# A change to a kernel

A Trainium2 kernel in Tile. Each change is traced through the code before it is run; then its result is given, and at the end why.

## The inputs

From the reference program:

~~~python
kernel_name = 'mk_hybrid_d1_jaxref_r4_aa5c6a'
~~~

The reference program's inputs, by name, type and shape:

~~~text
L0_attn_a_x: float32 [4, 1024, 256]
L0_attn_a_M_init: float32 [256, 256]
L0_attn_a_eta_w: float32 [256]
L0_attn_a_eta_b: float32 [1]
L0_attn_a_alpha_w: float32 [256]
L0_attn_a_alpha_b: float32 [1]
L0_attn_a_gate_w: float32 [256]
L0_attn_a_gate_b: float32 [1]
L0_attn_a_vg_w1: float32 [256, 256]
L0_attn_a_vg_w2: float32 [256, 256]
L0_attn_b_Wqkv: float32 [768, 256]
L0_attn_b_bqkv: float32 [768]
L0_attn_b_Wo: float32 [256, 256]
L0_attn_b_bo: float32 [256]
L0_ffn_gate_w: float32 [8, 256]
L0_ffn_w_gate: float32 [8, 256, 352]
L0_ffn_w_up: float32 [8, 256, 352]
L0_ffn_w_down: float32 [8, 352, 256]
L0_ffn_sw_gate: float32 [256, 352]
L0_ffn_sw_up: float32 [256, 352]
L0_ffn_sw_down: float32 [352, 256]
L0_ffn_shared_gate_w: float32 [1, 256]
~~~

## The kernel

This version passes the check below. Parts that the changes do not touch are left out, as marked.

~~~python
from contextlib import ExitStack, contextmanager, nullcontext
from itertools import chain
import numpy as np
import concourse.bass as bass
import concourse.tile as tile
from concourse import mybir
F32 = mybir.dt.float32
F16 = mybir.dt.float16
BF16 = mybir.dt.bfloat16
U32 = mybir.dt.uint32
I32 = mybir.dt.int32
AF = mybir.ActivationFunctionType
# ... lines 13 to 15 left out
B, S, D = 4, 1024, 256
NT = 8
EPS = 1e-5
NE, NI = 8, 352
CAP = 4096 + 160
RW = 2 * D + 2
SX = 2048.0
JC = ((0, 128), (128, 128), (256, 96))
def consts():
# ... lines 25 to 28 left out
    c["ones"] = np.ones((128, 128))
# ... lines 30 to 34 left out
    for tt in range(16):
        for b in range(4):
            sel5[32 * b + tt, tt, b] = 1
            sel5[32 * b + tt, tt, 4] = 1
    c["sel5"] = sel5.reshape(128, -1)
    selp = np.zeros((128, 16, 4))
    for tt in range(16):
        for b in range(4):
            selp[32 * b + 16 + tt, tt, b] = 1
# ... lines 44 to 52 left out
    c["own"] = (b_of[:, None] == np.arange(4)).astype(float)
    c["tri"] = (p[:, None] < p[None, :]).astype(float)
    c["i9"] = np.broadcast_to(np.arange(9.0), (128, 9))
    c["cap"] = np.broadcast_to(np.arange(9.0) * CAP, (128, 9))
    c["itile"] = np.broadcast_to(np.arange(80.0), (128, 80))
    c["pade"] = (p[:, None] // 16 == np.arange(8)).astype(float)
    c["prow"] = p[:, None].astype(float)
    c["padr"] = (p[:, None] % 16).astype(float)
    off, n = {}, 0
    for k, v in c.items():
        off[k] = (n, v.shape[1])
# ... lines 64 to 75 stand in the diff
    k.c = {n: cst[:, o : o + w] for n, (o, w) in COFF.items()}
    k.xr = [k.cp.tile([128, D], F32, name=f"xr{i}") for i in range(32)]
    return k
def psum(k, tag, bufs, name, half=False):
    if tag in RING and bufs > 1:
        k.turn[tag] = (k.turn.get(tag, -1) + 1) % bufs
# ... lines 82 to 88 stand in the diff
    for i, s in enumerate(srcs):
        st = pool.tile([128, 6], F32, tag=tag + "st", name=tag + "st")
        nc.vector.bn_stats(st, s)
        nc.vector.bn_aggr(mv[:, i], st)
    rs = pool.tile([128, n], F32, tag=tag + "rs", name=tag + "rs")
    ve = pool.tile([128, n], F32, tag=tag + "ve", name=tag + "ve")
    nm = pool.tile([128, n], F32, tag=tag + "nm", name=tag + "nm")
    nc.vector.tensor_scalar(ve, mv[:, :, 1], EPS, None, ALU.add)
    nc.gpsimd.tensor_tensor(rs, ve, k.mhalf[:, :n], ALU.pow)
    if scale != 1.0:
# ... lines 99 to 105 stand in the diff
        with tc.high_priority():
            r = next(gen, 0)
        if r == 0:
            return
        yield r
def phase_a(k):
    nc, tc, a, c = k.nc, k.tc, k.a, k.c
    with ExitStack() as es:
        p1 = es.enter_context(tc.tile_pool(name="a1", bufs=1))
        p2 = es.enter_context(tc.tile_pool(name="a2", bufs=2))
        p3 = es.enter_context(tc.tile_pool(name="a3", bufs=3))
        for tt in range(NT):
            for b in range(B):
                i = b * NT + tt
# ... lines 120 to 144 left out
        kmw = [p1.tile([128, B, 32], F32, name=f"kmw{i}") for i in range(NT)]
# ... lines 146 to 154 left out
        ems = [p1.tile([128, 256], F32, name=f"em{i}") for i in range(2)]
# ... lines 156 to 158 left out
        sc = p1.tile([128, 5], F32, name="sc")
        for t_ in (pst, sc):
# ... lines 161 to 163 left out
        nc.scalar.activation(sq, m0t, AF.Square, accum_out=n2p)
        n2b = p1.tile([128, 4], F32, name="n2b")
        nc.vector.tensor_copy(n2b, n2p.to_broadcast([128, 4]))
        pn = psum(k, "g", 2, "pn")
        nc.tensor.matmul(pn[:, :4], c["ones"], n2b, start=True, stop=True)
        n2 = p1.tile([128, 4], F32, name="n2")
        nc.vector.tensor_copy(n2, pn[:, :4])
        def prologue(tt):
            yield
            tiles = [k.xr[b * NT + tt] for b in range(B)]
            xh = [p2.tile([128, D], F32, tag=f"xh{b}", name=f"xh{b}", bufs=1) for b in range(B)]
            mv, rs = layernorm(k, p2, tiles, xh, "a")
            ss = p2.tile([128, B], F32, name="ss")
            nc.vector.tensor_tensor(ss, rs, rs, ALU.mult)
# ... lines 178 to 180 left out
            nc.gpsimd.tensor_tensor(rn, ss, k.mhalf[:, :B], ALU.pow)
            kw = kmw[tt]
            cmb = c["cm"][:, None, :].to_broadcast([128, B, 2])
            t0 = 2 * tt
# ... lines 185 to 187 left out
            pk = psum(k, "g", 2, "pk")
            for b in range(B):
                nc.tensor.matmul(pk[32 * b : 32 * b + 32, :256], kw[:, b], xh[b], start=True, stop=True, tile_position=(0, 32 * b))
            km = p2.tile([128, 256], F32, name="km", bufs=1)
            nc.vector.tensor_copy(km, pk[:, :256])
            yield
            xa = p2.tile([128, 2, B, 132], F32, name="xa")
            for kc in range(2):
                pt = psum(k, "g", 2, "pt")
# ... lines 197 to 202 stand in the diff
                nc.tensor.transpose(pz[:, kc * 128 : (kc + 1) * 128], km[:, kc * 128 : (kc + 1) * 128], c["ident"])
            nc.scalar.copy(zkw, pz[:, :256].rearrange("p (k r) -> p k r", k=2))
            zk4 = zkw.rearrange("p k (b i) -> p k b i", i=32)
            for kc in range(2):
                nc.vector.tensor_copy(xa[:, kc, :, 128:130], zk4[:, kc, :, 16 + t0 : 18 + t0])
                nc.vector.tensor_copy(xa[:, kc, :, 130:132], zk4[:, kc, :, t0 : t0 + 2])
                nc.vector.tensor_copy(kt[:, kc, :, t0 : t0 + 2], zk4[:, kc, :, t0 : t0 + 2])
            yield
            pm = psum(k, "g", 2, "pm")
            for kc in range(2):
                nc.tensor.matmul(pm[:, :256], zkw[:, kc], m0t[:, kc], start=kc == 0, stop=kc == 1)
# ... lines 214 to 219 stand in the diff
                for kc in range(2):
                    nc.tensor.matmul(pg[32 * b : 32 * b + 32, :132], kt[:, kc, b], xa[:, kc, b], start=kc == 0, stop=kc == 1, tile_position=(0, 32 * b))
            ge = p2.tile([128, 132], F32, name="ge")
            nc.vector.tensor_copy(ge, pg[:, :132])
            gb = p2.tile([128, 2, B, 64], F32, name="gb")
            gz = p2.tile([128, 2, 2, B], F32, name="gz")
            ts = p2.tile([128, 2], F32, name="ts")
            tj = p2.tile([128, 64], F32, name="tj")
            yy = p2.tile([128, 2, 4, 5], F32, name="yy")
            for ci in range(2):
                t = t0 + ci
                nc.gpsimd.tensor_tensor(gb[:, ci], ge[:, None, ci * 64 : ci * 64 + 64].to_broadcast([128, B, 64]), low[:, t, :, None].to_broadcast([128, B, 64]), ALU.mult)
                for j in range(2):
                    nc.vector.tensor_scalar(gz[:, ci, j], low[:, t], ge[:, 128 + 2 * j + ci : 129 + 2 * j + ci], None, ALU.mult)
                nc.scalar.activation(tj, ge[:, ci * 64 : ci * 64 + 64], AF.Tanh, bias=brow, scale=0.5, accum_out=ts[:, ci : ci + 1])
# ... lines 235 to 240 stand in the diff
            nc.tensor.matmul(pc[:, 0:32].rearrange("p (i f) -> p i f", f=4), c["ones"], yv[:, :, 0:4], start=True, stop=True)
            nc.tensor.matmul(pc[:, 32:40], c["bones"], yv[:, :, 4], start=True, stop=True)
            cf = p2.tile([128, 2, 4, 5], F32, name="cf")
            nc.vector.tensor_copy(cf[:, :, :, 0:4], pc[:, 0:32].rearrange("p (c i f) -> p c i f", f=4, i=4))
            nc.vector.tensor_copy(cf[:, :, :, 4], pc[:, 32:40].rearrange("p (c i) -> p c i", i=4))
            gt = p2.tile([128, 2, 5], F32, name="gt")
            nc.scalar.activation(gt, cf[:, :, 2], AF.Tanh, bias=bia[:, 2:3], scale=0.5)
            nc.vector.tensor_scalar(gt, gt, 0.5, 0.5, ALU.mult, ALU.add)
            cB = p2.tile([128, 2, 5], F32, name="cB")
            cA = p2.tile([128, 2, 5], F32, name="cA")
            nc.vector.tensor_scalar(cB, cf[:, :, 0], 0.1 / 64, 0.1, ALU.mult, ALU.add)
            nc.vector.tensor_tensor(cB, cB, gt, ALU.mult)
            nc.vector.tensor_scalar(cA, cf[:, :, 1], 0.25 / 64, -0.25, ALU.mult, ALU.add)
            nc.vector.tensor_tensor(cA, cA, gt, ALU.mult)
            nc.vector.tensor_scalar(cA, cA, 1.0, None, ALU.add)
            cAA = p2.tile([128, 2, 5], F32, name="cAA")
            cAB = p2.tile([128, 2], F32, name="cAB")
            cBB = p2.tile([128, 2], F32, name="cBB")
            nc.vector.tensor_tensor(cAA, cA, cA, ALU.mult)
            nc.vector.scalar_tensor_tensor(cAB, cA[:, :, 4], 2.0, cB[:, :, 4], ALU.mult, ALU.mult)
            nc.vector.tensor_tensor(cBB, cB[:, :, 4], cB[:, :, 4], ALU.mult)
            nc.vector.tensor_tensor(cBB, cBB, cf[:, :, 3, 4], ALU.mult)
            bs = p2.tile([128, 2], F32, name="bs")
            nc.vector.tensor_tensor(bs, sel5[:, t0 : t0 + 2, 4], cB[:, :, 4], ALU.mult)
            yield
            mx = p2.tile([128, 2, B, 128], F32, name="mx")
            for m in range(2):
                px = psum(k, "g", 2, "px")
# ... lines 269 to 277 stand in the diff
            wd4 = wd.rearrange("p k (b i) -> p k b i", i=32)
            g4 = g_.rearrange("p k (b i) -> p k b i", i=32)
            em, emn = ems[t % 2], ems[(t + 1) % 2]
            if t == 0:
                nc.vector.tensor_copy(em, mz)
# ... lines 283 to 289 stand in the diff
            else:
                pu = psum(k, "s", 1, "pu")
                tm = p2.tile([128, 2, B, 64], F32, name="tm", bufs=1)
                for b in range(B):
                    nc.scalar.activation(tm[:, :, b], mx[:, :, b, cs], AF.Copy, scale=pst[:, b : b + 1])
                for m in range(2):
# ... lines 296 to 301 stand in the diff
            sb = sc[:, 0:4, None].to_broadcast([128, B, 64])
            for m in range(2):
                for kc in range(2):
                    nc.tensor.matmul(ph[:, m * 256 : (m + 1) * 256], w1t[:, kc, m * 128 : (m + 1) * 128], uu[:, kc], start=kc == 0, stop=kc == 1)
            for m in range(2):
                nc.vector.tensor_tensor(hh[:, m], ph[:, m * 256 : (m + 1) * 256].rearrange("p (b t) -> p b t", b=B), sb, ALU.mult)
                nc.scalar.activation(th[:, m], hh[:, m], AF.Tanh, scale=0.5)
                nc.vector.scalar_tensor_tensor(st[:, m, :, cs], th[:, m], 1.0, hh[:, m], ALU.add, ALU.mult)
                if t < 15:
                    nc.vector.tensor_reduce(wd4[:, m, :, t], st[:, m, :, cs], AX.X, ALU.add)
            for m in range(2):
# ... lines 313 to 319 stand in the diff
            nc.vector.tensor_tensor(g4[:, 1, :, t], gz[:, ci, 1], sc[:, 0:4], ALU.mult)
            nc.vector.tensor_tensor(g4[:, 0, :, t], gp, sc[:, 0:4], ALU.mult)
            pe = psum(k, "e", 1, "pe")
            nc.tensor.matmul(pe[:, 256:512], g_[:, 1], em, start=True, stop=True)
            nc.tensor.matmul(pe[:, 0:256], g_[:, 0], em, start=True, stop=False)
            po = p2.tile([128, 1], F32, name="po")
            nc.vector.tensor_tensor(po, pst[:, 4:5], sc[:, 4:5], ALU.mult)
            vv = p2.tile([128, 256], F32, name="vv", bufs=1)
            nc.vector.scalar_tensor_tensor(vv, v0, po, pe[:, 256:512], ALU.mult, ALU.add)
            rf = p2.tile([128, 1], F32, name="rf")
            nc.vector.tensor_tensor(rf, cA[:, ci, 4:5], sc[:, 4:5], ALU.mult)
# ... lines 331 to 344 stand in the diff
            nc.scalar.activation(ej, pe[:, 0:256], AF.Square, accum_out=dots[:, 1:2])
            nc.vector.scalar_tensor_tensor(dj, pe[:, 0:256], 1.0, vv, ALU.mult, ALU.mult, accum_out=dots[:, 0:1])
            nc.vector.tensor_tensor(pst, pst, sc, ALU.mult)
            nc.vector.tensor_tensor(pst, pst, cA[:, ci], ALU.mult)
            nc.vector.tensor_tensor(n2, n2, cAA[:, ci, 0:4], ALU.mult)
            dx = p2.tile([128, 2], F32, name="dx")
            nc.vector.tensor_tensor(dx[:, 0:1], dots[:, 0:1], cAB[:, ci : ci + 1], ALU.mult)
# ... lines 352 to 372 stand in the diff
                nc.tensor.matmul(pf[:, 0:256], st[:, 1, b], w2h[:, 1], start=False, stop=False)
                for m in range(2):
# ... lines 375 to 399 stand in the diff
    nc, a, c = k.nc, k.a, k.c
    f = k.f = Ffn()
    cp = k.cp
    f.wgu8 = cp.tile([128, 2, 2, 2, NI], F16, name="wgu8")
    f.wd8 = cp.tile([128, 3, 2, D], F16, name="wd8")
    f.dgu = k.dp.tile([NE, 128, 8 * NI], F16, name="dgu")
    f.dd = k.dp.tile([NE, 128, 6 * D], F16, name="dd")
# ... lines 407 to 412 left out
    nc.vector.tensor_copy(f.one, c["ones"])
    def scales(amax, isc, n, tag):
# ... lines 415 to 422 left out
        sc = stage.tile([128, n], F32, tag=tag + "sc", name=tag + "sc")
        nc.vector.tensor_scalar(sc, sb.bitcast(F32), 2.0**14, None, ALU.mult)
        return sc
    f.z = cp.tile([128, RW], F16, name="zrow")
    nc.gpsimd.memset(f.z, 0.0)
    nc.gpsimd.memset(f.z[:, 2 * D :].bitcast(I32), NONE)
# ... lines 429 to 434 left out
    rs = scales(ra, f.rsc, 2, "r")
    f.wr = cp.tile([128, 2, 2, 9], F16, name="wr")
    for lo_, hi_, j in ((0, 8, 0), (8, 9, 1)):
        nc.vector.tensor_scalar(f.wr[:, :, 0, lo_:hi_], rw[:, :, lo_:hi_], rs[:, j : j + 1], None, ALU.mult)
        nc.vector.scalar_tensor_tensor(f.wr[:, :, 1, lo_:hi_], rw[:, :, lo_:hi_], rs[:, j : j + 1], f.wr[:, :, 0, lo_:hi_], ALU.mult, ALU.subtract)
    nc.vector.tensor_scalar(f.rsc[:, 0:1], f.rsc[:, 0:1], 1 / SX, None, ALU.mult)
    nc.vector.tensor_scalar(f.rsc[:, 1:2], f.rsc[:, 1:2], 0.5 / SX, None, ALU.mult)
    f.tg = cp.tile([128, 9], F32, name="tg")
    f.ty = cp.tile([128, 9], F32, name="ty")
    def outscales(es):
        nc.vector.tensor_scalar(f.tg[:, es], f.isc[:, es, 0], 0.5 / SX, None, ALU.mult)
        nc.vector.scalar_tensor_tensor(f.ty[:, es], f.isc[:, es, 0], 2.0**31, f.isc[:, es, 1], ALU.mult, ALU.mult)
        nc.vector.tensor_tensor(f.ty[:, es], f.ty[:, es], f.isc[:, es, 2], ALU.mult)
    for e in (8, 0, 1, 2, 3, 4, 5, 6, 7):
# ... lines 449 to 452 left out
        rawd = stage.tile([128, 3, D], F32, tag="rawd", name="rawd", bufs=1)
# ... lines 454 to 459 left out
        sc = scales(am, f.isc[:, e], 3, "e")
# ... lines 461 to 463 left out
        else:
            wgu = stage.tile([128, 2, 2, 2, NI], F16, tag="wgu", name="wgu", bufs=1)
            wd = stage.tile([128, 3, 2, D], F16, tag="wd", name="wd", bufs=1)
# ... lines 467 to 470 left out
        ):
            nc.scalar.activation(r_, r_, AF.Copy, scale=sc[:, j : j + 1])
            nc.scalar.copy(hi, r_)
# ... lines 474 to 481 left out
def ffn_load(k, pool):
# ... lines 483 to 492 left out
    for j in range(3):
        for h in range(2):
            t_ = f.wd[j, h] = pool.tile([128, NE, D], F16, name=f"wd{n}")
            nc.sync.dma_start(t_, f.dd.rearrange("e p (n o) -> p e n o", o=D)[:, :, n])
# ... lines 497 to 499 left out
class Grp:
    def __init__(self, k, name, n):
# ... lines 502 to 505 left out
        rows = NE * CAP + self.unused * 128
        self.buf = k.dp.tile([rows, RW], F16, name=f"buf{name}")
        self.ys = k.dp.tile([2 * n * 128, D], F32, name=f"ys{name}")
# ... lines 509 to 514 left out
    def _nodep(self, k, ins):
        for q in self.scat:
            k.tc.declare_no_dep(ins.ins, q, reason="rows are distinct")
        self.scat.append(ins.ins.name)
class Gates:
    def __init__(self, k, name):
        self.w = k.cp.tile([128, 32, 2], F32, name=f"w{name}")
        self.sg = k.cp.tile([128, 32], F32, name=f"sg{name}")
def ffn_front(k, p, gates, j0, gs, tiles):
    nc, c, f = k.nc, k.c, k.f
# ... lines 525 to 541 stand in the diff
        ops = [(0, 0, 0), (0, 0, 1), (1, 1, 0), (1, 1, 1), (2, 0, 0), (3, 1, 0)]
        for m, (q, kc, h) in enumerate(ops):
            nc.tensor.matmul(o, xt[:, q, i * 128 : (i + 1) * 128], f.wr[:, kc, h], start=m == 0, stop=m == 5)
    ls = p.tile([128, n, 9], F32, tag="fls", name="fls")
    nc.vector.tensor_copy(ls, pl[:, : n * 9].rearrange("p (i e) -> p i e", e=9))
    mx = p.tile([128, n, 8], F32, tag="fmx", name="fmx")
    ix = p.tile([128, n, 8], U32, tag="fix", name="fix")
    for i in range(n):
        nc.vector.max(mx[:, i], ls[:, i, 0:8])
        nc.vector.max_index(ix[:, i], mx[:, i], ls[:, i, 0:8])
# ... lines 552 to 558 left out
    pp = psum(k, *k.ft, "pp")
# ... lines 560 to 571 left out
    slot = p.tile([128, n, 2], U32, tag="fslot", name="fslot")
    nc.vector.tensor_copy(slot, sl)
    for q in range(2):
        for i in range(n):
# ... lines 576 to 580 left out
            g._nodep(k, nc.gpsimd.indirect_dma_start(g.buf[:, :], bass.IndirectOffsetOnAxis(ap=slot[:, i, q : q + 1], axis=0), xs[i], None))
    d = p.tile([128, n], F32, tag="fd", name="fd")
    nc.vector.tensor_tensor(d, mx[:, :, 1], mx[:, :, 0], ALU.subtract)
    nc.scalar.activation(d, d, AF.Exp, scale=f.rsc[:, 0:1])
    d1 = p.tile([128, n], F32, tag="fd1", name="fd1")
    nc.vector.tensor_scalar(d1, d, 1.0, None, ALU.add)
    nc.vector.reciprocal(gates.w[:, j0 : j0 + n, 0], d1)
    nc.vector.tensor_tensor(gates.w[:, j0 : j0 + n, 1], d, gates.w[:, j0 : j0 + n, 0], ALU.mult)
    sg = gates.sg[:, j0 : j0 + n]
    nc.scalar.activation(sg, ls[:, :, 8], AF.Tanh, scale=f.rsc[:, 1:2])
# ... lines 591 to 593 left out
def ffn_shared(k, p, xt, sgs, tiles):
    nc, f = k.nc, k.f
    n = len(tiles)
# ... lines 597 to 599 left out
    for j, (j0, jw) in enumerate(JC):
        th = p.tile([128, 512], F32, tag="sth", name="sth", bufs=1)
        h32 = p.tile([128, 512], F32, tag="sh32", name="sh32")
        for g in range(2):
            pg = psum(k, *k.fs, f"sg{g}")
            for m, (kc, q, h) in enumerate(ops):
                nc.tensor.matmul(pg[:jw, :W], f.wgu8[:, kc, g, h, j0 : j0 + jw], xt[:, q], start=m == 0, stop=m == 5)
            if g == 0:
                nc.scalar.activation(th[:jw, :W], pg[:jw, :W], AF.Tanh, scale=f.tg[:jw, 8:9])
# ... lines 609 to 613 left out
        nc.scalar.copy(h16[:jw, 0, :W], h32[:jw, :W])
        k.lo.tensor_tensor(h16[:jw, 1, :W], h32[:jw, :W], h16[:jw, 0, :W], ALU.subtract)
        ht.append(h16)
        yield
    for i in range(n):
        py = psum(k, *k.fy, "spy")
        ops = [(j, h, w) for j in range(3) for h, w in ((0, 0), (0, 1), (1, 0))]
        for m, (j, h, w) in enumerate(ops):
# ... lines 622 to 629 stand in the diff
        pass
    return r
def ffn_table(k, p, g, big=None):
    nc, c, f = k.nc, k.c, k.f
    n = g.ntl
    def table(name):
        if big:
            return big.tile([128, n, 9], F32, name=name, bufs=1)
# ... lines 638 to 642 left out
    nc.vector.scalar_tensor_tensor(zf, g.base, 1.0, c["pade"], ALU.mult, ALU.mult, accum_out=zb)
# ... lines 644 to 657 left out
    nc.vector.memset(zt.rearrange("p (e c) -> p e c", c=RW)[:, :, 2 * D :].bitcast(I32), NONE)
# ... lines 659 to 689 left out
        nc.vector.memset(g.ei[:, n:], 0)
        nc.vector.memset(g.ri[:, n:], 0)
    nc.vector.tensor_scalar(g.ei[:, 0:n, 0], ef, float(NE - 1), float(NI), ALU.min, ALU.mult)
    nc.vector.tensor_scalar(g.ei[:, 0:n, 1], ef, float(NE - 1), float(D), ALU.min, ALU.mult)
    nc.vector.tensor_scalar(g.ri[:, 0:n], rw, 0.0, float(NE * CAP + g.unused * 128 - 128), ALU.max, ALU.min)
    g.tg = k.cp.tile([128, n], F32, name=f"tg{g.name}")
    g.ty = k.cp.tile([128, n], F32, name=f"ty{g.name}")
    pick(f.tg, g.tg)
# ... lines 698 to 703 stand in the diff
    def __call__(self, ins):
        if self.last is not None:
            self.tc.add_manual_dep(ins.ins, self.last.ins.name, mybir.DependencyInfo(mybir.DependencyClass.NoSync, mybir.DependencyReason.DATA), reason="order")
        self.last = ins
        return ins
def ffn_tiles(k, p, gs, hook=None):
    nc, tc, f = k.nc, k.tc, k.f
    todo = [(g, i) for g in gs for i in range(g.ntl)]
# ... lines 712 to 719 left out
    def fetch(tab, engine):
        return nc.values_load_multi_w_load_instructions(tab, engines=[engine], skip_runtime_bounds_check_because=why)[1]
    def load(i):
        g, gi = todo[i]
        rows = NE * CAP + g.unused * 128
        if gi % 4 == 0:
            with after(tc, peq, 1):
                vs = fetch(g.ei[0:1, gi : gi + 4].rearrange("p t q -> p (t q)"), mybir.EngineType.PE)
            for q in range(2 * min(4, g.ntl - gi)):
                ers[i + q // 2, q % 2] = nc.s_assert_within(vs[q], 0, (NE - 1) * (NI, D)[q % 2], skip_runtime_bounds_check_because=why)
            with after(tc, spq, 3):
                vs = fetch(g.ri[0:1, gi : gi + 4], mybir.EngineType.SP)
            with after(tc, acq, 1):
                va = fetch(g.ri[0:1, gi : gi + 4], mybir.EngineType.Activation)
            for q in range(min(4, g.ntl - gi)):
                rws[i + q] = [nc.s_assert_within(v[q], 0, rows - 128, skip_runtime_bounds_check_because=why) for v in (vs, va)]
        rr, rs = rws.pop(i)
        xts[i] = p.tile([128, 4, 128], F16, tag="ext", name="ext", bufs=PRE + 2)
        spq.append(nc.sync.dma_start_transpose(xts[i], g.buf[bass.ds(rr, 128), 0 : 2 * D]))
        ixs[i] = p.tile([128, 1], I32, tag="eix", name="eix", bufs=12)
        ixl = nc.scalar.dma_start(ixs[i], g.buf[bass.ds(rs, 128), 2 * D :].bitcast(I32))
        for q in g.scat:
            tc.add_manual_dep(ixl.ins, q, mybir.DependencyInfo(mybir.DependencyClass.Sync, mybir.DependencyReason.DATA), reason="rows")
            tc.add_manual_dep(spq[-1].ins, q, mybir.DependencyInfo(mybir.DependencyClass.Sync, mybir.DependencyReason.DATA), reason="rows")
    def up(i):
        g, gi = todo[i]
        xt = xts.pop(i)
        pgu = [psum(k, "s", 4, f"eg{j}") for j in range(2)]
# ... lines 748 to 753 left out
        nc.scalar.activation(th, pgu[0][:, :NI], AF.Tanh, scale=g.tg[:, gi : gi + 1])
# ... lines 755 to 758 left out
        nc.scalar.copy(hh[:, 0, :NI], h32)
        nc.vector.tensor_tensor(hh[:, 1, :NI], h32, hh[:, 0, :NI], ALU.subtract)
        h16s[i] = p.tile([128, 2, 3, 128], F16, tag="eh16", name="eh16", bufs=LAG)
        spq.append(nc.sync.dma_start_transpose(h16s[i].rearrange("p h j t -> p (h j) t"), hh.rearrange("p h i -> p (h i)")))
    def down(i):
        g, gi = todo[i]
        h16 = h16s.pop(i)
        py = psum(k, "y", 2, "epy")
        m = 0
        for j, (j0, jw) in enumerate(JC):
            for h, w in ((0, 0), (0, 1), (1, 0)):
                wv = f.wd[j, w].rearrange("p e o -> p (e o)")[:jw, bass.ds(ers[i, 1], D)]
                lm = pin(nc.tensor.matmul(py[:, 0:D], h16[:jw, h, j], wv, start=m == 0, stop=m == 8))
                m += 1
        peq.append(lm)
        y = p.tile([128, D], F32, tag="ey", name="ey", bufs=3)
        acq.append(nc.scalar.activation(y, py[:, 0:D], AF.Copy, scale=g.ty[:, gi : gi + 1]))
        sc = nc.gpsimd.indirect_dma_start(g.ys[:, :], bass.IndirectOffsetOnAxis(ap=ixs.pop(i), axis=0), y, None, bounds_check=2 * g.n * 128 - 1, oob_is_err=False)
        for q in g.done:
            tc.declare_no_dep(sc.ins, q, reason="rows are distinct")
        g.done.append(sc.ins.name)
    for i in range(PRE):
        load(i)
    for i in range(len(todo) + LAG):
        if i + PRE < len(todo):
            load(i + PRE)
        if i < len(todo):
# ... lines 786 to 788 left out
        if hook and i < len(todo) + 1:
            hook(i)
def ffn_combine(k, p, g, j, w, xr, tag="cr", bufs=2):
    nc, tc = k.nc, k.tc
    r = p.tile([128, 2 * D], F32, tag=tag, name="cr", bufs=bufs)
    ld = nc.sync.dma_start(r.rearrange("p (q d) -> p q d", q=2), g.ys.rearrange("(q t p) d -> t p q d", q=2, p=128)[j])
    for q in g.done:
        tc.add_manual_dep(ld.ins, q, mybir.DependencyInfo(mybir.DependencyClass.Sync, mybir.DependencyReason.DATA), reason="rows")
    for q in range(2):
        nc.vector.scalar_tensor_tensor(xr, r[:, q * D : (q + 1) * D], w[:, q : q + 1], xr, ALU.mult, ALU.add)
class Att:
    pass
def pow2(k, pool, v, n, top, tag):
# ... lines 802 to 810 left out
    sc = pool.tile([128, n], F32, tag=tag + "sc", name=tag + "sc")
    nc.vector.tensor_scalar(sc, sb.bitcast(F32), 2.0**top, None, ALU.mult)
    return sc, inv
MTOP = 2.0**15
TWO = float(np.full(2, MTOP, np.float16).view(np.float32)[0])
def att_prep(k, p1, stage):
# ... lines 817 to 839 left out
    nc.vector.scalar_tensor_tensor(t.qsc, sq, 1 / SX, iws[:, 0:2], ALU.mult, ALU.mult)
    t.vsc = p1.tile([128, 1], F32, name="vsc")
    nc.vector.tensor_scalar(t.vsc, iws[:, 2:3], 1 / SX, None, ALU.mult)
# ... lines 843 to 849 left out
VW = 17 * 16 + 15
def phase_b(k, ap, before, after_b, delayed):
# ... lines 852 to 860 left out
    va = [ap.tile([128, NT, VW], F32, name="va0")]
# ... lines 862 to 870 left out
    def ones(i):
# ... lines 872 to 875 left out
    def pjt():
        pj.append(pj.pop(0))
        return pj[-1]
    xts = {}
    def project_ln(b, cast=nc.gpsimd.tensor_copy, lo=nc.gpsimd):
        if b:
            xt = p1.tile([128, 4, S], F16, tag="bxt", name="bxt")
            xts[b] = [xt[:, :, i * 512 : (i + 1) * 512] for i in range(2)]
        else:
            xts[b] = [k.fp.tile([128, 4, 512], F16, tag="fxt", name="fxt") for i in range(2)]
# ... lines 886 to 900 stand in the diff
            xt = xts[b][i // 4]
            pv = psum(k, *pjt(), "bpv")
            ops = [(0, 0, 0), (0, 0, 1), (1, 1, 0), (1, 1, 1), (2, 0, 0), (3, 1, 0)]
            for m, (q, kc, h) in enumerate(ops):
                nc.tensor.matmul(pv[:, 0:256], xt[:, q, i % 4 * 128 : (i % 4 + 1) * 128], t.w[:, kc, h, 2], start=m == 0, stop=m == 5)
            nc.vector.scalar_tensor_tensor(
                v[:, i, 0:272].rearrange("p (h d) -> p h d", d=17)[:, :, 0:16],
                pv[:, 0:256].rearrange("p (h d) -> p h d", d=16), t.vsc, t.bv.rearrange("p (h d) -> p h d", d=16), ALU.mult, ALU.add)
            yield
    def project_qk(b, hf):
        if b:
            out = p1.tile([128, 2, 2, S], F16, tag="qk16", name="qk16")
        for g in range(2):
            for n in range(2):
                pq = psum(k, *pjt(), "bpq")
# ... lines 916 to 918 left out
                q32 = k.fp.tile([128, 512], F32, tag="sh32", name="q32")
                nc.scalar.activation(q32, pq, AF.Identity, scale=t.qsc[:, g : g + 1], bias=t.bqk[:, g, hf : hf + 1])
                cs = slice(n * 512, (n + 1) * 512)
                o = out[:, g, :, cs] if b else k.fp.tile([128, 2, 512], F16, tag=f"sh16{(2 * g + n) % 3}", name="qk16", bufs=1)
# ... lines 923 to 941 left out
    def kpair(n, pr):
        return ks[n][pr][:, 0] if len(ks[n]) > 1 else ks[n][0][:, pr]
# ... lines 944 to 948 left out
    def gate():
        with ExitStack() as es:
            for m in ():
                es.enter_context(tc.issue_after(m.ins))
            yield
    def max_part(b, qd, u, j):
        n = slot(b, qd)
        pr, qt = u % 2, u // 2
        if u % 8 == 0 and j == 0:
            mxs[b, qd] = k.fp.tile([128, 2, 4, 4], F32, tag="mx", name="mx")
        mx = mxs[b, qd]
        n2, h = divmod(j, 2)
        pm = psum(k, *mt[0], "pm")
        pin(nc.tensor.matmul(pm, qs[n][h][:, pr, qt * 128 : (qt + 1) * 128], kpair(n, pr)[:, n2 * 512 : (n2 + 1) * 512], start=True, stop=True))
        marks["dve"] = nc.vector.tensor_reduce(mx[:, n2, 2 * pr + h, qt % 4 : qt % 4 + 1], pm, AX.X, ALU.max)
    def max_rows(b, qd, qh):
        n = slot(b, qd)
        mx = mxs[b, qd]
        nc.vector.tensor_tensor(mx[:, 0], mx[:, 0], mx[:, 1], ALU.max)
        pt = psum(k, *mt[1], "pmt")
        nc.tensor.transpose(pt[0:16, 0:128], mx[:, 0].rearrange("p a q -> p (a q)"), c["ident"])
        m16 = k.fp.tile([16, 2, 128], F16, tag="m16", name="m16")
        nc.scalar.activation(m16[:, 0], pt[0:16, 0:128], AF.Copy, scale=-1 / MTOP)
        nc.vector.scalar_tensor_tensor(m16[:, 1], pt[0:16, 0:128], -1 / MTOP, m16[:, 0], ALU.mult, ALU.subtract)
        md = k.dp.tile([2, 4, 512], F16, name=f"md{b}_{qd}_{qh}")
# ... lines 974 to 978 left out
    def scores(b, qd, qh, kt, q):
        n = slot(b, qd)
        pr, h = q // 2, 1 - q % 2
        psx = psum(k, "st", 3, "psx")
        o = 64 * h
        pin(nc.tensor.matmul(psx, kpair(n, pr)[o : o + 64, kt * 128 : (kt + 1) * 128], qs[n][h][o : o + 64, pr, qh * 512 : (qh + 1) * 512], start=True, stop=True))
        pt = p2.tile([128, 512], F32, tag="pt", name="pt", bufs=8)
        marks["act"] = nc.scalar.activation(pt, psx, AF.Exp, scale=t.esc)
        ptl[b, qd, qh, kt, 2 * pr + h] = pt
    oc = {}
    od = [k.dp.tile([16, 32, S], F32, name=f"od{b}") for b in range(B)]
    def values(b, qd, qh, kt):
        if kt == 0:
            pvs[b, qd, qh] = psum(k, "pv", 1, "pv")
# ... lines 993 to 997 left out
        if kt == 7:
            oe = p2.tile([128, 512], F32, tag="oe", name="oe")
            nc.scalar.copy(oe, pv)
# ... lines 1001 to 1011 left out
    def out_steps(b):
# ... lines 1013 to 1015 left out
        yield from out_proj(k, oc, b, 0, S, ("e", 1))
# ... lines 1017 to 1033 left out
    def start():
        pj[:] = [("t", 2)]
        ones(0)
        yield from before(0)
        yield from project_ln(0, nc.scalar.copy, nc.vector)
        yield from project_qk(0, 0)
        yield from project_v(0)
        yield from project_qk(0, 1)
        qs.append([k.fp.tile([128, 4, 512], F16, tag="fxt", name="qs0").rearrange("p (a c) s -> p a (c s)", a=2) for _ in range(2)])
        ks.append([k.fp.tile([128, 2, 512], F16, tag=f"sh16{i}", name="ks0", bufs=1).rearrange("p (a c) s -> p a (c s)", a=1) for i in range(2)])
# ... lines 1044 to 1050 left out
    def main(q1, q2):
        nonlocal p1, p2
        p1, p2 = q1, q2
        for i in range(NQ):
            q = p1.tile([128, 2, 2, S], F16, name=f"qs{i + 1}")
            qs.append([q[:, 0], q[:, 1]])
            ks.append([p1.tile([128, 2, S], F16, name=f"ks{i + 1}")])
        va.append(p1.tile([128, NT, VW], F32, name="va1"))
# ... lines 1059 to 1061 left out
        ones(1)
# ... lines 1063 to 1065 left out
        fill = iter(())
        for b in range(B):
            side = beside(b)
            due, gen = next(side)
            for u in range(64):
# ... lines 1071 to 1080 left out
                with gate():
                    while gen and u >= due:
                        if next(gen, 0) != 0:
                            break
                        due, gen = next(side, (0, None))
                    else:
                        next(fill, 0)
                if b and u == 24:
                    fill = chain(fill, after_b(b - 1))
            while gen:
                run(gen)
                due, gen = next(side, (0, None))
        run(fill)
        return od[B - 1]
    return start(), main
def normal(k, p, pr, od, oc, b, hf, s0, n):
# ... lines 1097 to 1103 left out
    nc.vector.reciprocal(dn, dn)
    rd = k.dp.tile([8, n], F32, name=f"rd{b}_{hf}_{s0}")
    nc.sync.dma_start(rd.rearrange("h (s q) -> (h s) q", q=w), dn)
    for h0 in range(0, n, 512):
        R = pr.tile([128, 512], F32, tag="R", name="R", bufs=1)
# ... lines 1109 to 1111 left out
def out_proj(k, oc, b, s0, n, tag):
    nc = k.nc
    for i in range(n // 128):
        po = psum(k, *tag, "bpo")
        for hf in range(2):
            nc.tensor.matmul(po[:, 0:256], oc[b, hf][:, i * 128 : (i + 1) * 128], k.t.wo[:, hf], start=hf == 0, stop=hf == 1)
        x = k.xr[b * NT + s0 // 128 + i]
        nc.vector.tensor_tensor(x, x, po[:, 0:256], ALU.add)
        yield
def build(nc, tc, a, only=None):
    with ExitStack() as es:
        k = setup(nc, tc, a, es)
        k.dp = es.enter_context(tc.tile_pool(name="dram", bufs=1, space=bass.MemoryType.DRAM))
        k.mhalf = k.cp.tile([128, 32], F32, name="mhalf")
        k.phalf = k.cp.tile([128, 8], F32, name="phalf")
        nc.gpsimd.memset(k.mhalf, -0.5)
        nc.gpsimd.memset(k.phalf, 0.5)
        fp = k.fp = es.enter_context(tc.tile_pool(name="ffn", bufs=2))
        ap = es.enter_context(tc.tile_pool(name="att", bufs=1))
        def fronts(g, i0, tiles):
            for j in tiles:
                ts = [k.xr[i] for i in range(j, j + 4)]
                for xt in ffn_front(k, fp, gates1, j, [(g, i - i0) for i in range(j, j + 4)], ts):
                    yield
                yield from ffn_shared(k, fp, xt, [gates1.sg[:, i : i + 1] for i in range(j, j + 4)], ts)
        def combine(g, i0, i, p=None):
            ffn_combine(k, p or fp, g, i - i0, gates1.w[:, i], k.xr[i], *(("fin", 4) if p else ()))
# ... lines 1139 to 1145 left out
        def shared_late(b):
            xt = fp.tile([128, 4, 512], F16, tag="fxt", name="fxt")
            nc.scalar.dma_start(xt, xtd[b])
            run(ffn_shared(k, fp, xt, [gates0.sg[:, j : j + 1] for j in range(16 + b, 32, B)], [k.xr[b * NT + 4 + i] for i in range(4)]))
        def first(t):
            ts = [k.xr[b * NT + t] for b in range(B)]
            for xt in ffn_front(k, fp, gates0, t * B, [g0_of(b, t) for b in range(B)], ts):
                yield
            if t < 4:
                yield from ffn_shared(k, fp, xt, [gates0.sg[:, t * B + b : t * B + b + 1] for b in range(B)], ts)
            else:
# ... lines 1157 to 1162 stand in the diff
            for r in phase_a(k):
                if r is not None and only != "A":
                    if r == 0:
                        g0 = [Grp(k, "0", NT), Grp(k, "1", 3 * NT)]
# ... lines 1167 to 1184 stand in the diff
        def before(b):
            for t in range(NT):
                ffn_combine(k, fp, *g0_of(b, t), gates0.w[:, t * B + b], k.xr[b * NT + t])
                if t % 2:
                    yield
        def after_b(b):
            return fronts(g1, 0, [b * NT, b * NT + 4])
        vs = ExitStack()
        start, main = phase_b(k, vs.enter_context(tc.tile_pool(name="b0", bufs=1)), before, after_b, lambda: delayed())
        with tc.tile_pool(name="w", bufs=1, reuse_waits="tile") as wp, tc.tile_pool(name="et", bufs=2, reuse_waits="tile") as ep, tc.tile_pool(name="ps4", bufs=1, space=PSUM, reuse_waits="tile") as k.ps:
            with tc.high_priority():
                ffn_table(k, fp, g0[0])
            ffn_table(k, fp, g0[1])
            ffn_load(k, wp)
            ffn_tiles(k, ep, g0, lambda i: next(start, 0) if i > 27 else 0)
            run(start)
        g1, g2, gates1 = Grp(k, "2", 3 * NT), Grp(k, "3", NT), Gates(k, "1")
        def delayed():
            k.ft, k.fs, k.fy, k.lo = ("e", 1), ("e", 1), ("e", 1), nc.gpsimd
        with tc.tile_pool(name="b1", bufs=1, reuse_waits="tile") as p1, tc.tile_pool(name="b2", bufs=2, reuse_waits="tile") as p2, tc.tile_pool(name="ps2", bufs=1, space=PSUM, reuse_waits="tile") as k.ps:
            od = main(p1, p2)
            ffn_table(k, fp, g1)
        vs.close()
        with tc.tile_pool(name="w", bufs=1, reuse_waits="tile") as wp, tc.tile_pool(name="et", bufs=2, reuse_waits="tile") as ep, tc.tile_pool(name="ps4", bufs=1, space=PSUM, reuse_waits="tile") as k.ps:
            k.ft, k.fs, k.fy, k.lo = ("t", 2), ("s", 4), ("y", 2), nc.vector
            oc = {}
            def rest():
                for s0 in (0, 512):
# ... lines 1213 to 1215 left out
                    yield from out_proj(k, oc, 3, s0, 512, ("t", 2))
                yield from fronts(g2, 24, [24, 28])
                ffn_table(k, fp, g2)
            steps = rest()
            ffn_load(k, wp)
            todo = list(range(24))
            def hook(i):
                if next(steps, 0) == 0:
                    for _ in range(2):
                        if i > g1.ntl + 2 and todo:
                            combine(g1, 0, todo.pop(0))
            ffn_tiles(k, ep, [g1, g2], hook)
            for i in todo:
# ... lines 1229 to 1257 left out
def kernel(**inputs):
    import concourse.bacc as _bacc
    from concourse.bass_utils import run_bass_kernel_spmd as _run
# ... lines 1261 to 1268 left out
~~~

## The check

Each version is built for the chip and then run in the instruction-level simulator with its race detector on. The run must end, and the outputs must be finite and agree with the reference within bounds. A version can fail by a data race, a semaphore race, a deadlock, NaN or inf, wrong values, a read of memory that it has not written, or a refusal by the build. The simulator fills memory that was never written with NaN and refuses most reads of bytes that still belong to an earlier tile. Tile gives a tile its slot at its first write; tiles of one tag take their slots in the order in which the code first writes them, while other ready work may be reordered; a deadlock over slots is found when the kernel is built. The race detector takes semaphore waits and drains, with what follows from them, as order. Queue order serves between TensorE's matmuls and transposes, except in the row-tile case below; on another engine it does not order a compute instruction's write after an earlier compute instruction's read, whatever the distance. It also counts as data races, when nothing orders them, two engines on one PSUM bank and 32-partition quadrant, reads included; two matmuls from different row tiles of one tiling mode into one bank and quadrant; and two Pool instructions in which different Q7 cores both read or both write the same 16 partitions, the cores being counted from each operand's start partition. A wait on an engine's compute instruction covers its earlier compute instructions. Most reads of SBUF or PSUM bytes last written under another tensor's name are refused, padding included.

## Change 1, to the kernel above

~~~diff
--- before.py
+++ after.py
@@ -64,12 +64,13 @@
         n += v.shape[1]
     return off, np.concatenate(list(c.values()), 1).astype(np.float32)
 COFF, CVAL = consts()
+PT, POP = 1, 3
 class Ctx:
     pass
 def setup(nc, tc, a, es):
     k = Ctx()
     k.nc, k.tc, k.a, k.es = nc, tc, a, es
-    k.turn = {}
+    k.turn, k.rows = {}, {}
     k.cp = es.enter_context(tc.tile_pool(name="const", bufs=1))
     cst = k.cp.tile([128, CVAL.shape[1]], F32, name="cst")
     nc.sync.dma_start(cst, a["cst"])
@@ -82,7 +83,7 @@
         tag, bufs = f"{tag}{k.turn[tag]}", 1
     return k.ps.tile([128, 1024], F16, tag=tag, bufs=bufs, name=name) if half else k.ps.tile([128, 512], F32, tag=tag, bufs=bufs, name=name)
 RING = ("s", "t")
-def layernorm(k, pool, srcs, outs, tag, scale=1.0):
+def layernorm(k, pool, srcs, outs, tag, scale=1.0, turns=None):
     nc = k.nc
     n = len(srcs)
     mv = pool.tile([128, n, 2], F32, tag=tag + "mv", name=tag + "mv")
@@ -99,7 +100,9 @@
         nc.vector.tensor_scalar(rs, rs, scale, None, ALU.mult)
     nc.vector.scalar_tensor_tensor(nm, mv[:, :, 0], -1.0, rs, ALU.mult, ALU.mult)
     for i, s in enumerate(srcs):
-        nc.scalar.activation(outs[i], s, AF.Identity, bias=nm[:, i : i + 1], scale=rs[:, i : i + 1])
+        ins = nc.scalar.activation(outs[i], s, AF.Identity, bias=nm[:, i : i + 1], scale=rs[:, i : i + 1])
+        if turns and i in turns:
+            k.tc.add_manual_dep(ins.ins, turns[i].ins.name, mybir.DependencyInfo(mybir.DependencyClass.NoSync, mybir.DependencyReason.DATA), reason="order")
     return mv, rs
 def urgent(tc, gen):
     while True:
@@ -197,6 +200,7 @@
                 for b in range(B):
                     nc.tensor.transpose(pt[:, b * 128 : (b + 1) * 128], xh[b][:, kc * 128 : (kc + 1) * 128], c["ident"])
                 nc.scalar.copy(xa[:, kc, :, 0:128], pt.rearrange("p (b t) -> p b t", b=B))
+                yield
             zkw = p2.tile([128, 2, 128], F32, name="zkw")
             pz = psum(k, "g", 2, "pz")
             for kc in range(2):
@@ -214,6 +218,7 @@
             mz = p2.tile([128, 256], F32, name="mz")
             nc.vector.tensor_scalar(mz, pm[:, :256], c["r16"], None, ALU.mult)
             nc.vector.tensor_tensor(v0, v0, pm[:, :256], ALU.add)
+            pr[tt] = [mz]
             yield
             pg = psum(k, "g", 2, "pg")
             for b in range(B):
@@ -235,6 +240,7 @@
                 nc.vector.tensor_scalar(yy[:, ci, 0:2], s3[:, 0:2], ts[:, ci : ci + 1], None, ALU.mult)
                 nc.vector.tensor_scalar(yy[:, ci, 2], s3[:, 2], ge[:, 130 + ci : 131 + ci], None, ALU.mult)
                 nc.vector.tensor_scalar(yy[:, ci, 3], sel5[:, t], ge[:, 130 + ci : 131 + ci], None, ALU.mult)
+            yield
             pc = psum(k, "g", 2, "pc")
             pcv = pc[:, :40].rearrange("p (i f) -> p i f", f=5)
             yv = yy.rearrange("p c i f -> p (c i) f")
@@ -269,9 +275,11 @@
                 for kc in range(2):
                     nc.tensor.matmul(px, m0t[:, kc, m * 128 : (m + 1) * 128], xa[:, kc, :, 0:128], start=kc == 0, stop=kc == 1)
                 nc.scalar.copy(mx[:, m], px.rearrange("p (b t) -> p b t", b=B))
-            pr[tt] = mx, mz, gb, gz, cA, bs, cAA, cAB, cBB
-        def step(t, pr, ut, st):
-            mx, mz, gb, gz, cA, bs, cAA, cAB, cBB = pr[t // 2]
+                yield
+            pr[tt] = mz, mx, gb, gz, cA, bs, cAA, cAB, cBB
+        tail = []
+        def step(t, ut, st):
+            mz, mx, gb, gz, cA, bs, cAA, cAB, cBB = pr[t // 2]
             ci = t % 2
             cs = slice(ci * 64, ci * 64 + 64)
             wd, g_ = wide[ci], gw[ci]
@@ -283,7 +291,6 @@
             if t >= 2:
                 nc.vector.memset(wd4[:, :, :, t - 2], 0.0)
                 nc.vector.memset(g4[:, :, :, t - 2], 0.0)
-            yield
             uu = p2.tile([128, 2, B, 64], F32, name="uu")
             if t == 0:
                 nc.vector.tensor_copy(uu, mx[:, :, :, cs])
@@ -296,6 +303,8 @@
                     nc.tensor.matmul(pu[:, m * 256 : (m + 1) * 256], em[:, m * 128 : (m + 1) * 128], gb[:, ci], start=True, stop=True)
                     nc.vector.tensor_tensor(uu[:, m], tm[:, m], pu[:, m * 256 : (m + 1) * 256].rearrange("p (b t) -> p b t", b=B), ALU.add)
             yield
+            if tail:
+                tail.pop()()
             ph = psum(k, "s", 1, "ph")
             hh = p2.tile([128, 2, B, 64], F32, name="hh", bufs=1)
             th = p2.tile([128, 2, B, 64], F32, name="th", bufs=1)
@@ -313,7 +322,6 @@
                 nc.gpsimd.tensor_tensor(ut[:, m, :, cs], uu[:, m], sb, ALU.mult)
             if t == 15:
                 return
-            yield
             gp = p2.tile([128, 4], F32, name="gp")
             nc.vector.tensor_tensor(gp, selp[:, t], pst[:, 0:4], ALU.mult)
             nc.vector.tensor_tensor(gp, gp, gz[:, ci, 0], ALU.add)
@@ -331,14 +339,13 @@
             nc.vector.tensor_scalar(rf, rf, c["n16"], c["r16"], ALU.mult, ALU.add)
             ek = p2.tile([128, 256], F32, name="ek", bufs=1)
             if ci == 1:
-                nc.vector.scalar_tensor_tensor(ek, em, rf, pr[t // 2 + 1][1], ALU.mult, ALU.add)
+                nc.vector.scalar_tensor_tensor(ek, em, rf, pr[t // 2 + 1][0], ALU.mult, ALU.add)
             else:
                 nc.vector.tensor_scalar(ek, em, rf, None, ALU.mult)
+            yield
             for kc in range(2):
                 nc.tensor.matmul(pe[:, 0:256], wd[:, kc], w2m[:, kc], start=False, stop=kc == 1)
-            yield
             nc.vector.scalar_tensor_tensor(emn, pe[:, 0:256], bs[:, ci : ci + 1], ek, ALU.mult, ALU.add)
-            yield
             dots = p2.tile([128, 2], F32, name="dots")
             dj = p2.tile([128, 256], BF16, name="dj", bufs=1)
             ej = p2.tile([128, 256], BF16, name="ej", bufs=1)
@@ -352,21 +359,23 @@
             nc.vector.scalar_tensor_tensor(dx[:, 1:2], dots[:, 1:2], cBB[:, ci : ci + 1], dx[:, 0:1], ALU.mult, ALU.add)
             ys = p2.tile([128, 4], F32, name="ys")
             nc.vector.tensor_scalar(ys, sel5[:, t, 0:4], dx[:, 1:2], None, ALU.mult)
-            pd = psum(k, "g", 2, "pd")
-            nc.tensor.matmul(pd[:, 0:4], c["ones"], ys, start=True, stop=True)
-            nc.vector.tensor_tensor(n2, n2, pd[:, 0:4], ALU.add)
-            nc.vector.tensor_scalar(n2, n2, 0.0, None, ALU.max)
-            nr = p2.tile([128, 4], F32, name="nr")
-            nc.gpsimd.tensor_tensor(nr, n2, k.phalf[:, :4], ALU.pow)
-            nc.vector.tensor_scalar(nr, nr, 1e-6, None, ALU.add)
-            nc.vector.reciprocal(nr, nr)
-            nc.vector.tensor_scalar(sc[:, 0:4], nr, 30.0, 1.0, ALU.mult, ALU.min)
-            sj = p2.tile([128, 4], F32, name="sj")
-            nc.vector.scalar_tensor_tensor(sj, sc[:, 0:4], 1.0, c["own"], ALU.mult, ALU.mult, accum_out=sc[:, 4:5])
-            nc.vector.tensor_tensor(sj, sc[:, 0:4], sc[:, 0:4], ALU.mult)
-            nc.vector.tensor_tensor(n2, n2, sj, ALU.mult)
+            def norm():
+                pd = psum(k, "g", 2, "pd")
+                nc.tensor.matmul(pd[:, 0:4], c["ones"], ys, start=True, stop=True)
+                nc.vector.tensor_tensor(n2, n2, pd[:, 0:4], ALU.add)
+                nc.vector.tensor_scalar(n2, n2, 0.0, None, ALU.max)
+                nr = p2.tile([128, 4], F32, name="nr")
+                nc.gpsimd.tensor_tensor(nr, n2, k.phalf[:, :4], ALU.pow)
+                nc.vector.tensor_scalar(nr, nr, 1e-6, None, ALU.add)
+                nc.vector.reciprocal(nr, nr)
+                nc.vector.tensor_scalar(sc[:, 0:4], nr, 30.0, 1.0, ALU.mult, ALU.min)
+                sj = p2.tile([128, 4], F32, name="sj")
+                nc.vector.scalar_tensor_tensor(sj, sc[:, 0:4], 1.0, c["own"], ALU.mult, ALU.mult, accum_out=sc[:, 4:5])
+                nc.vector.tensor_tensor(sj, sc[:, 0:4], sc[:, 0:4], ALU.mult)
+                nc.vector.tensor_tensor(n2, n2, sj, ALU.mult)
+            tail.append(norm)
+            yield
         def finish(tt, ut, st):
-            yield
             for b in range(B):
                 pf = psum(k, "g", 2, "pf")
                 nc.tensor.matmul(pf[:, 0:256], st[:, 0, b], w2h[:, 0], start=True, stop=False)
@@ -375,25 +384,29 @@
                     nc.tensor.matmul(pf[:, m * 128 : (m + 1) * 128], ut[:, m, b], c["ident"], start=False, stop=m == 1)
                 i = b * NT + tt
                 nc.vector.tensor_tensor(k.xr[i], k.xr[i], pf[:, 0:256], ALU.add)
-                if b % 2:
-                    yield
+                yield
         pr = {}
         yield from prologue(0)
-        yield from prologue(1)
-        old = None
+        fin = None
         for tt in range(NT):
             ut = p2.tile([128, 2, B, 128], F32, name="ut")
             st = p2.tile([128, 2, B, 128], F32, name="st")
-            yield from urgent(tc, step(2 * tt, pr, ut, st))
-            if old:
-                yield from finish(*old)
-                yield old[0]
-            yield from urgent(tc, step(2 * tt + 1, pr, ut, st))
-            if tt + 2 < NT:
-                yield from prologue(tt + 2)
-            old = (tt, ut, st)
-        yield from finish(*old)
-        yield old[0]
+            pro = prologue(tt + 1) if tt + 1 < NT else iter(())
+            for ci in range(2):
+                for _ in urgent(tc, step(2 * tt + ci, ut, st)):
+                    for _ in range(2):
+                        next(pro, 0)
+                    r = None
+                    if fin and next(fin, 0) == 0:
+                        fin, r = None, tt - 1
+                    yield r
+            run(pro)
+            if fin:
+                run(fin)
+                yield tt - 1
+            fin = finish(tt, ut, st)
+        yield from fin
+        yield NT - 1
 class Ffn:
     pass
 def ffn_prep(k, stage):
@@ -525,17 +538,15 @@
     n = len(tiles)
     xt = p.tile([128, 4, n * 128], F16, tag="fxt", name="fxt")
     xn = [p.tile([128, D], F32, tag=f"fxn{i}", name=f"fxn{i}", bufs=1) for i in range(n)]
-    layernorm(k, p, tiles, xn, "f", SX)
-    yield
+    layernorm(k, p, tiles, xn, "f", SX, k.rows)
     xs = [p.tile([128, RW], F16, tag=f"fxs{i}", name=f"fxs{i}") for i in range(n)]
     ids = [x[:, 2 * D :].bitcast(I32) for x in xs]
     for i in range(n):
-        nc.scalar.copy(xs[i][:, 0:D], xn[i])
+        k.rows[i] = nc.scalar.copy(xs[i][:, 0:D], xn[i])
         k.lo.tensor_tensor(xs[i][:, D : 2 * D], xn[i], xs[i][:, 0:D], ALU.subtract)
         k.lo.tensor_scalar(ids[i], c["prow"], float(gs[i][1] * 128), None, ALU.add)
         nc.sync.dma_start_transpose(xt[:, :, i * 128 : (i + 1) * 128], xs[i][:, 0 : 2 * D])
-        if i % 2:
-            yield
+    yield
     pl = psum(k, *k.ft, "pl")
     for i in range(n):
         o = pl[:, i * 9 : i * 9 + 9]
@@ -622,8 +633,7 @@
             jw = JC[j][1]
             nc.tensor.matmul(py[:, 0:D], ht[j][:jw, h, i * 128 : (i + 1) * 128], f.wd8[:jw, j, w], start=m == 0, stop=m == len(ops) - 1)
         nc.vector.scalar_tensor_tensor(tiles[i], py[:, 0:D], sgs[i], tiles[i], ALU.mult, ALU.add)
-        if i % 2:
-            yield
+        yield
 def run(gen):
     r = None
     for r in gen:
@@ -698,6 +708,13 @@
     pick(f.ty, g.ty)
 def after(tc, queue, n):
     return tc.issue_after(queue[-n].ins) if len(queue) >= n else nullcontext()
+def in_order(nc, tc, engine, i):
+    last = None
+    for x in list(nc.cur_bb.bb.instructions)[i:]:
+        if x.engine == engine:
+            if last:
+                tc.add_manual_dep(x, last, mybir.DependencyInfo(mybir.DependencyClass.NoSync, mybir.DependencyReason.DATA), reason="order")
+            last = x.name
 class Line:
     def __init__(self, tc):
         self.tc, self.last = tc, None
@@ -886,15 +903,14 @@
         for g in range(2):
             tiles = [k.xr[b * NT + g * 4 + i] for i in range(4)]
             xn = [k.fp.tile([128, D], F32, tag=f"fxn{i}", name=f"bxn{i}", bufs=1) for i in range(4)]
-            layernorm(k, k.fp, tiles, xn, "b", SX)
-            yield
+            layernorm(k, k.fp, tiles, xn, "b", SX, k.rows)
             for i in range(4):
                 xs = k.fp.tile([128, RW], F16, tag=f"fxs{i}", name="bxs")
-                cast(xs[:, 0:D], xn[i])
+                k.rows[i] = cast(xs[:, 0:D], xn[i])
                 lo.tensor_tensor(xs[:, D : 2 * D], xn[i], xs[:, 0:D], ALU.subtract)
                 nc.sync.dma_start_transpose(xts[b][g][:, :, i * 128 : (i + 1) * 128], xs[:, 0 : 2 * D])
                 nc.gpsimd.tensor_tensor(tiles[i], tiles[i], t.bo, ALU.add)
-                yield
+            yield
     def project_v(b):
         v = va[b % 2]
         for i in range(NT):
@@ -1157,6 +1173,7 @@
                 for b in range(B):
                     nc.sync.dma_start(xtd[b, :, :, (t - 4) * 128 : (t - 3) * 128], xt[:, :, b * 128 : (b + 1) * 128])
         with tc.tile_pool(name="stage", bufs=1) as st:
+            first_ins = len(nc.cur_bb.bb.instructions)
             prep = chain(ffn_prep(k, st), iter((0,))) if only != "A" else iter(())
             todo = []
             turn = 0
@@ -1167,18 +1184,20 @@
                         gates0 = Gates(k, "0")
                     todo.append(first(r))
                 turn += 1
-                next(prep, 0) if turn % 3 == 0 else None
-                if todo and next(todo[0], 0) == 0:
-                    todo.pop(0)
+                next(prep, 0) if turn % PT == 0 else None
+                for _ in range(POP):
+                    if todo and next(todo[0], 0) == 0:
+                        todo.pop(0)
             if only == "A":
                 for i in range(32):
                     nc.sync.dma_start(a["out"][i * 128 : (i + 1) * 128], k.xr[i])
                 ps.close()
                 return
             run(prep)
+            for gen in todo:
+                run(gen)
+            in_order(nc, tc, mybir.EngineType.PE, first_ins)
             att_prep(k, ap, st)
-        for gen in todo:
-            run(gen)
         for b in range(B):
             shared_late(b)
         ps.close()
~~~

### Trace

**1. The hunks.**
- `PT, POP = 1, 3`; `k.rows = {}`.
- `layernorm(..., turns)` adds NoSync edges from a new ACT activation to a recorded earlier cast of row `i`.
- Prologue: new yields after each `xa` copy, before `pc` and after each `mx` copy. `pr[tt] = [mz]` is set early, and `mz` moves to index 0.
- `step`: three yields remain (after `uu`, before the `wd` matmuls into `pe`, at the end). The norm moves into closure `norm`, called in the next step. `finish` yields after each b.
- Driver: `prologue(tt+1)` and `finish(tt-1)` interleave with steps of tt.
- `ffn_front`, `ffn_shared`, `project_ln`: yields moved, `k.rows` recorded.
- `in_order` chains PE instructions since `first_ins`; `todo` drains before `att_prep`.

**2. Is `pr[t // 2 + 1][0]` set when step 2tt+1 reads it?** Each step yield gives two `next(pro, 0)`. Step 2tt gives 6, and the first yield of step 2tt+1 gives 2 more, so 8 precede the read. Printed prologue yields: first line, after `km`, kc=0, kc=1, before `pm`, after `v0`. The sixth next sets `pr[tt] = [mz]`, leaving room for two yields in unseen lines. For tt=7, t=14 has ci=0 and t=15 returns first. The nine-way unpack at tt+1 follows `run(pro)`; tile 0 uses `yield from prologue(0)`.

**3. Is the delayed norm equivalent?** Step t+1 before its first yield reads `em`, `gb`, `mx` and `pst`, but not `sc` or `n2`. `pst` was already updated in step t with the old `sc`, as before. `tail.pop()()` runs before `sb`'s consumers, `ph`, `po`, `rf` and `n2 * cAA`. Step 0 has an empty tail and the initial `sc`. Step 14's norm is popped in step 15, before `st` and `ut`. The closure holds that call's own `ys`; with two slots, `ys` of t+2 is written after norm t has been emitted. Nothing stale is read.

**4. Does `v0` differ?** Previously tiles 0 and 1 were in `v0` before step 0; now step 2tt computes `vv` after only two nexts, without tile tt+1. `kw` feeds columns at t0 and 16+t0, and `zk4[:, kc, :, t0 : t0 + 2]` holds the current keys, so the contribution of tt+1 lies in other rows 32b+i. The result of `vv` goes only to `dots`, then `dx`, then `ys = sel5[:, t, 0:4] * dx`, and `sel5` is one only at row 32b+t. That row belongs to tile t//2, which is complete. The missing rows are multiplied by zero, and are finite since `v0` was already an accumulator before the first addition. `bs` likewise selects row t. `kt` is used only in prologues, whose order is unchanged.

**5. Two-slot tiles.** `gb`, `gz`, `mx`, `mz`, `cA` of tt+1 take slots of tt-1. Their last readers are in step 2tt-1 or an earlier step, all emitted already; the deferred norm reads none of them. `ut`, `st` of tt are read by `finish(tt)`, which ends by `run(fin)` in tt+1; the next user of that slot is tt+2. `xh` and `km`, with one slot, stay inside sequential prologues. `ek` and `vv` span a yield, but only the next step rewrites them.

**6. Finish and the index it yields.** For tt=1 there are 3+3 step yields. `finish(0)` yields four times, and the fifth next returns 0, so `fin, r = None, tt - 1` gives r=0 at the second yield of step 3. At tt=7 there are 3+1 nexts, so `run(fin)` completes it and 6 is yielded; then 7. Each index appears once, after all four `k.xr` additions.

**7. Is prep far enough for the first `first(0)`?** Prologue 0 has 10 printed yields, tile 0 has 6, and the fifth of tile 1 carries r=0: turn 21, with 21 prep steps. Before, by printed yields: 10 + 15 + 5 + 3 + 1 = 34 turns, divided by three = 11. Prep is further along, so `f.wr`, `f.tg` and `wgu8` exist at least as surely.

**8. Can PE order deadlock on PSUM slots?** Code order is feasible if no tile is live across a yield while a sibling takes its slot. Tag `g`: `pt`, `pz`, `pm`, `pg`, `pc`, `px`, `pd`, `pf` are each evacuated before the next yield. Tag `s`: `pu` ends before the yield and `ph` starts after it. Tag `e`: `pe` is half accumulated at `yield`, its `wd` matmuls following. Printed prologue and finish use only `g`. The phase-A values of `k.ft`, `k.fs`, `k.fy` and the PSUM use of `scales` are in lines left out; another `e` tile there would block, but no printed line shows one. `pl`, `pp`, the `sg` tiles and `spy` do not themselves span yields.

**9. The open `pe` group.** `pe[:, 0:256]` starts with start=True after the other half has finished. DVE reads of `pe[:, 256:512]` against later matmuls are a same-bank pair that Tile serialises. The extra matmuls of other generators use other banks, so the first_mm clearing stated by the Trainium skill's PSUM page, per bank and quadrant, does not reach this group.

**10. NoSync edges.** In `in_order` each edge points to an earlier PE instruction, so there is no cycle. TensorE queue order serves, and the visible column tiles all use row 0. In `layernorm` the edge points back to an earlier cast, ACT or Pool. Memory safety of one-slot `fxn{i}` comes from the tile's release, which covers both cast and `lo.tensor_tensor`; the edge adds only order. Rows are recorded atomically now, since yields between `layernorm` and the casts are gone.

**11. Later generators.** `for xt in ffn_front` still needs the last yielded value; lines 591–593 are untouched. In `rest()` a front plus shared had 3+3+2 visible yields and now has 1+3+4, the same total, so `ffn_table(k, fp, g2)` is not later than before. `project_ln` yields less, so side work runs earlier; the `due` values that guard it are left out. `before(0)` comes first in `start`, so its use of `g.done` is unchanged.

**12. Moving `todo` before `att_prep`.** The fronts use `fp` and `k.ps`, both open, and weights are complete after `run(prep)`. `shared_late` still follows the `xtd` writes. No new buffer is added.

**13. Weighing.** No fault follows from printed lines. The riskiest access is the early read of `pr[t // 2 + 1][0]`, closed by `pr[tt] = [mz]` within the eight nexts. The remaining risk is a slot cycle through `pe` held open under PE order, and the unseen `due` schedule. The forecast is a pass.

Verdict before the run: it passes the check (chance of passing: 80 in 100).

### Result

The version passed the check.

## Why change 1 passed

A near version deadlocked:

~~~text
DeadlockException: Deadlock detected!
Tile bxn2_16130 (needed by I-16154, InstActivation from kernel.py::103) is waiting for a slot of tag 'fxn2' of pool 'ffn' (bufs=1); all of that tag's slots are held by fxn2_15385.
Tile bxn3_16131 (needed by I-16155, InstActivation from kernel.py::103) is waiting for a slot of tag 'fxn3' of pool 'ffn' (bufs=1); all of that tag's slots are held by fxn3_15386.
Tile fxs0_19507 (needed by I-19513, InstTensorScalarPtr from kernel.py::548) is waiting for a slot of tag 'fxs0' (without tag= or offset=, a tile's tag is its name) of pool 'ffn' (bufs=2); all of that tag's slots are held by fxs0_15876, fxs0_17983.
[cut]
~~~

From that version to this one:

~~~diff
--- before.py
+++ after.py
@@ -540,5 +540,4 @@
     xn = [p.tile([128, D], F32, tag=f"fxn{i}", name=f"fxn{i}", bufs=1) for i in range(n)]
     layernorm(k, p, tiles, xn, "f", SX, k.rows)
-    yield
     xs = [p.tile([128, RW], F16, tag=f"fxs{i}", name=f"fxs{i}") for i in range(n)]
     ids = [x[:, 2 * D :].bitcast(I32) for x in xs]
@@ -548,6 +547,5 @@
         k.lo.tensor_scalar(ids[i], c["prow"], float(gs[i][1] * 128), None, ALU.add)
         nc.sync.dma_start_transpose(xt[:, :, i * 128 : (i + 1) * 128], xs[i][:, 0 : 2 * D])
-        if i % 2:
-            yield
+    yield
     pl = psum(k, *k.ft, "pl")
     for i in range(n):
@@ -907,5 +905,4 @@
             xn = [k.fp.tile([128, D], F32, tag=f"fxn{i}", name=f"bxn{i}", bufs=1) for i in range(4)]
             layernorm(k, k.fp, tiles, xn, "b", SX, k.rows)
-            yield
             for i in range(4):
                 xs = k.fp.tile([128, RW], F16, tag=f"fxs{i}", name="bxs")
@@ -914,5 +911,5 @@
                 nc.sync.dma_start_transpose(xts[b][g][:, :, i * 128 : (i + 1) * 128], xs[:, 0 : 2 * D])
                 nc.gpsimd.tensor_tensor(tiles[i], tiles[i], t.bo, ALU.add)
-                yield
+            yield
     def project_v(b):
         v = va[b % 2]
~~~

The easiest place to break is the single-slot tag `fxn{i}`, shared by `ffn_front` (`fxn`) and `project_ln` (`bxn`). In `main`, one loop advances either `gen` or `fill`, so `fill`, which holds the fronts, can be paused at a yield while `gen` runs `project_ln`. Now `layernorm(k, p, tiles, xn, "f", SX, k.rows)` and all four iterations of casts and subtractions stand together before the single `yield`. `project_ln` likewise yields only after its four rows. All visible readers of `xn` are therefore emitted before a sibling can write the tag.

The near version yielded after `layernorm` and at `if i % 2`. Its message fits a front paused after i = 1: only `bxn2` and `bxn3` are reported waiting, on `fxn2_15385` and `fxn3_15386`, whose casts come after that yield.

The cycle is likely this: `bxn2` needs the front's row-2 readers. Those readers write `fxs2`, whose turn comes after the `bxs` of row 2 that was written first in code, and that `bxs` needs `bxn2`. The waiting `fxs0_19507` is likely downstream. The deciding rule is the stated one, that tiles of one tag are first written in code order, together with the message; no skill page decides it.

The trace in hindsight. The trace reached the pass without closing the risk that the near version shows. Step 8 tested tiles held across a yield only for PSUM tags. Step 10 noted that "yields between `layernorm` and the casts are gone", but used this for the recorded rows and never asked who else takes the single `fxn{i}` slot. Step 11 recounts correctly: 3+3+2 and 1+3+4 are both 8 visible yields. It left the unseen `due` values open. Step 8 also rested on left-out phase-A values of `k.ft`, `k.fs`, `k.fy`. The pass settles both for this build and the simulator: no slot cycle arises. It does not settle the chip, which was not run.

To carry over. When generators that share a tag with one slot are interleaved, check that no yield lies between a tile's first write and its last reader, for SBUF tags as well as PSUM tags, and follow the order of the tags those readers write.
